# A change to a kernel

A Trainium2 kernel in Tile. Each change is traced through the code before it is run; then its result is given, and at the end why.

## The kernel

This version passes the check below. Parts that the changes do not touch are left out, as marked.

~~~python
from contextlib import ExitStack
import numpy as np
import concourse.bass as bass
import concourse.tile as tile
from concourse import mybir
from concourse.masks import make_identity
from concourse._compat import with_exitstack
F32 = mybir.dt.float32
AF = mybir.ActivationFunctionType
ALU = mybir.AluOpType
AX = mybir.AxisListType
PSUM = bass.MemoryType.PSUM
DRAM = bass.MemoryType.DRAM
B, H, W, C = 8, 56, 56, 192
NT = H * W
HC = 96
TT = 392
NTT = NT // TT
# ... lines 19 to 24 left out
HEADS, HD, WN = 6, 32, 49
C2 = 384
EXP = 768
NPAIR = H // 2
NB = NPAIR + 3
ZP = 2 * W + 1
WS = 64
OP = 2 * WS
# ... lines 33 to 38 stand in the diff
_VECS = [
# ... lines 40 to 46 stand in the diff
NV = 0
for _n, _k in _VECS:
    VOFF[_n] = NV
    NV += _k
def _reversed(ap):
    dims = [list(d) for d in ap.ap]
    step, num = dims[-1]
    return bass.AP(ap.tensor, ap.offset + (num - 1) * step, dims[:-1] + [[-step, num]])
@with_exitstack
def kernel_body(ctx: ExitStack, tc: tile.TileContext, a: dict, out: bass.AP):
    nc = tc.nc
    nimg = a["x"].shape[0]
    const = ctx.enter_context(tc.tile_pool(name="const", bufs=1))
    dram = ctx.enter_context(tc.tile_pool(name="dram", bufs=1, space=DRAM))
    def load_image(b):
        t = big.tile([HC, 2, NT], F32, tag="big", name=f"x_{b}")
# ... lines 63 to 65 left out
    def load_halves(pool, src, name):
        t = pool.tile([128, 3, NH], F32, name=name)
        for s in range(2):
            nc.sync.dma_start(
                t[64 * s:64 * s + 64], src.rearrange("(j p) n -> p j n", p=64)[:, :, s * NH:(s + 1) * NH]
            )
        return t
    def resident(name, eng=nc.sync, pool=const):
        t = pool.tile(list(a[name].shape), F32, name=name + "_sb", bufs=1)
        eng.dma_start(t, a[name])
        return t
    vecs = resident("vecs")
    gmath = resident("gmath")
    def vec(name, i=0, rows=128):
        o = VOFF[name] + i
        return vecs[0:rows, o:o + 1]
    ident = const.tile([128, 128], F32, name="ident")
    make_identity(nc, ident)
    ones = const.tile([128, 128], F32, name="ones")
# ... lines 85 to 92 stand in the diff
    nc.gpsimd.memset(eps6, 1e-6)
    lsb = const.tile([128, 3], F32, name="lsb")
    nc.vector.tensor_tensor(
        lsb, vecs[:, VOFF["b1"]:VOFF["b1"] + 3], vecs[:, VOFF["ls"]:VOFF["ls"] + 3], ALU.mult
    )
    toep = [dram.tile([NSUB, 64, W, 64], F32, name=f"toep{i}") for i in range(2)]
    qvw = [dram.tile([NSUB, W, H, 64], F32, name=f"qvw{b}") for b in range(nimg)]
    qvh = [dram.tile([NSUB, NT, 64], F32, name=f"qvh{b}") for b in range(nimg)]
    x1 = [dram.tile([C, NT], F32, name=f"x1_{b}") for b in range(nimg)]
    bmask = dram.tile([8, 128, 3 * 4 * 2 * WN], F32, name="bmask")
# ... lines 103 to 108 stand in the diff
        mv = pool.tile([HC, 2, 2], F32, name="gn_mv")
        for k in range(2):
            for t in range(NTT):
                nc.vector.bn_stats(st[:, k, t, :], x[:, k, bass.ts(t, TT)])
            nc.vector.bn_aggr(mv[:, k, :], st[:, k].rearrange("p t s -> p (t s)"))
        gm = psum.tile([HC, 2], F32, name="gn_ps", tag="gn_ps", bufs=1)
        nc.tensor.matmul(gm, gmat, mv[:, :, 0], start=True, stop=True)
        mean = pool.tile([HC, 2], F32, name="gn_mean")
        nc.vector.tensor_copy(mean, gm)
        d = pool.tile([HC, 2], F32, name="gn_d")
        nc.vector.tensor_tensor(d, mv[:, :, 0], mean, ALU.subtract)
        nc.vector.tensor_tensor(d, d, d, ALU.mult)
        nc.vector.tensor_tensor(d, d, mv[:, :, 1], ALU.add)
        gv = psum.tile([HC, 2], F32, name="gn_ps2", tag="gn_ps", bufs=1)
        nc.tensor.matmul(gv, gmat, d, start=True, stop=True)
        sc = pool.tile([HC, 2], F32, name="gn_sc")
        nc.scalar.activation(sc, gv, AF.Sqrt, bias=eps5[0:HC])
        nc.vector.reciprocal(sc, sc)
# ... lines 127 to 153 stand in the diff
        vps = psum.tile([128, 2, 512], F32, name="ln_var", tag="ln_var", bufs=1)
        for t in range(NTT):
            g, j = divmod(t, 2)
            xs = X[:, :, bass.ts(t, TT)]
            mp = psum.tile([P, TT], F32, name="ln_mean", tag="ln_b", bufs=2)
            for k in range(NC):
                nc.tensor.matmul(mp, mean_w, X[:, k, bass.ts(t, TT)], start=(k == 0), stop=(k == NC - 1))
            nc.vector.tensor_tensor(xs, xs, mp.unsqueeze(1).to_broadcast([P, NC, TT]), ALU.subtract)
            sq = pool.tile([P, NC, TT], F32, name="ln_sq", bufs=2)
            nc.scalar.activation(sq, xs, AF.Square)
            for k in range(NC):
                nc.tensor.matmul(
                    vps[32 * g:32 * g + 32, j, 0:TT], mean_w[:, 0:32], sq[:, k, :],
                    start=(k == 0), stop=(k == NC - 1),
                )
        rs = pool.tile([128, 2, TT], F32, name="ln_rs", bufs=1)
        nc.scalar.activation(rs, vps[:, :, 0:TT], AF.Sqrt, bias=eps)
        nc.vector.reciprocal(rs, rs)
        for t in range(NTT):
            g, j = divmod(t, 2)
            xs = X[:, :, bass.ts(t, TT)]
            bp = psum.tile([P, TT], F32, name="ln_rstd", tag="ln_b", bufs=2)
            nc.tensor.matmul(
# ... lines 177 to 182 stand in the diff
        nc.scalar.dma_start(pos, a["pos"])
        wsT = pool.tile([32, 2, 3, 32], F32, name="wsT", bufs=1)
        nc.scalar.dma_start(wsT, a["wsT"])
        woT = pool.tile([32, 2, D1], F32, name="woT", bufs=1)
        nc.scalar.dma_start(woT, a["woT"])
        so = VOFF["slope"]
        pw = pool.tile([128, 5, 56], F32, name="pw", bufs=1)
# ... lines 190 to 201 left out
        dec = pool.tile([128, 5, 111], F32, name="dec", bufs=1)
        nc.vector.tensor_copy(dec[:, :, 55:111], pw)
        nc.vector.tensor_copy(_reversed(dec[:, :, 0:55]), pw[:, :, 1:56])
        for i in range(2):
# ... lines 206 to 208 left out
            for l in range(3):
                nc.vector.tensor_scalar_max(h, h, 0.0)
                ps = psum.tile([128, 2, 512], F32, name="hps", tag="qv")
# ... lines 212 to 237 left out
    def build_bias_mask(psum):
        with tc.tile_pool(name="bm", bufs=2) as pool:
            rev = pool.tile([WN, WN], F32, name="rev", bufs=1)
# ... lines 241 to 256 left out
            for g in range(8):
                mk = pool.tile([128, 4, WN], F32, name="mk")
                nc.gpsimd.memset(mk, 0.0)
                for r in range(2):
                    nc.gpsimd.dma_start(mk[64 * r:64 * r + WN], mask[g, r])
                bm = pool.tile([128, 3, 4, 2, WN], F32, name="bmt")
                for h in range(HEADS):
                    nc.vector.tensor_tensor(
# ... lines 265 to 271 stand in the diff
        gn_stats_halves(x, pool, psum, sc, sh)
# ... lines 273 to 278 stand in the diff
                ns = slice(n * D1 // 2, (n + 1) * D1 // 2)
                ps = [psum.tile([2 * W, 2, 512], F32, name=f"qv{s}", tag="qv") for s in range(2)]
                for which in range(2):
                    for j in range(3):
                        for s in range(2):
                            nc.tensor.matmul(
                                ps[s][:, which, 0:D1 // 2], xn[64 * s:64 * s + 64, j, bass.ts(i, 2 * W)],
                                w_qv[64 * s:64 * s + 64, j, which, ns], start=(j == 0), stop=(j == 2),
                            )
                for s in range(2):
                    act = pool.tile([2 * W, 2, D1 // 2], F32, name="act", bufs=4)
                    nc.vector.tensor_tensor(act, ps[s][:, :, 0:D1 // 2], b_qv[:, :, ns], ALU.add)
                    nc.scalar.activation(act, act, AF.Silu)
                    nc.vector.tensor_tensor(qv[:, s, ns], act[:, 0], act[:, 1], ALU.mult)
            for s in range(2):
                h0 = H // 2 * s + 2 * i
                nc.sync.dma_start(
                    qvh[b][:, h0 * W:(h0 + 2) * W].rearrange("s t d -> t s d"),
                    qv[:, s].rearrange("t (s d) -> t s d", d=64),
                )
                for r in range(2):
                    nc.sync.dma_start(
# ... lines 301 to 308 stand in the diff
        xn = pool.tile([128, 3, NH], F32, name="xn0", bufs=1)
        for j in range(3):
            nc.vector.tensor_scalar(
                xn[:, j], x[:, j], scsh[:, b, 0, j:j + 1], scsh[:, b, 1, j:j + 1], ALU.mult, ALU.add
            )
        for g, (chunks, subs) in enumerate(PASSES):
# ... lines 315 to 318 left out
            for t, s in enumerate(subs):
# ... lines 320 to 325 left out
                for d0 in range(0, nd, 8):
# ... lines 327 to 333 left out
                    dst = o[0:rows, :, nd * t + d0:nd * t + d0 + 8]
                    src = op[0:rows].rearrange("p d h -> p h d")
# ... lines 336 to 344 left out
                    ps = psum.tile([128, 2, 512], F32, name="pj", bufs=1)
# ... lines 346 to 380 left out
    def layer1(x, b):
        with ExitStack() as st:
            pool = st.enter_context(tc.tile_pool(name=f"l1_{b}", bufs=2))
            xn = big.tile([HC, 2, NT], F32, tag="big", name=f"xn1_{b}")
            with tc.tile_pool(name=f"l1a_{b}", bufs=2, space=PSUM) as psum:
# ... lines 386 to 389 left out
            psum = st.enter_context(tc.tile_pool(name=f"l1p_{b}", bufs=2, space=PSUM))
# ... lines 391 to 399 left out
            for g in range(8):
                bm = pool.tile([128, 3, 8 * WN], F32, name="bm")
# ... lines 402 to 455 left out
                mx = pool.tile([128, 24], F32, name="mx")
# ... lines 457 to 464 left out
                for i in range(6):
                    tp = psum.tile([WN, 4, 128], F32, name="et_ps", tag="et")
# ... lines 467 to 486 left out
                for k in range(2):
                    ps = psum.tile([HC, 7, W], F32, name="pr", tag="mm")
                    pf = ps.rearrange("p h w -> p (h w)")
                    for m in range(2):
                        nc.tensor.matmul(
                            pf, w_proj[:, m, k * HC:(k + 1) * HC], oa[:, m].rearrange("p h w -> p (h w)"),
                            start=(m == 0), stop=(m == 1),
                        )
                    for dr, sr, dcol, scol in rolled(g):
                        xs = xo[:, k, sr, scol]
# ... lines 497 to 608 stand in the diff
            pool = st.enter_context(tc.tile_pool(name="cv", bufs=2))
            psum = st.enter_context(tc.tile_pool(name="cvp", bufs=3, space=PSUM))
            for g in range(C // CG):
                cs = slice(g * CG, g * CG + CG)
                wt = pool.tile([ZP, CG, BAND], F32, name="wt")
                for r in range(2):
                    nc.sync.dma_start(
                        wt[r * W:(r + 1) * W],
                        bass.AP(band.tensor, band.offset + (2 * g * CG + r) * BL, [[1, W], [2 * BL, CG], [1, BAND]]),
                    )
                nc.sync.dma_start(wt[2 * W:ZP].rearrange("p c n -> p (c n)"), row[g:g + 1])
                zc = pool.tile([ZP, nimg, CG, NB], F32, name="zc")
# ... lines 621 to 623 left out
                yc = pool.tile([OP, nimg, CG, NPAIR], F32, name="yc")
                for c4 in range(0, CG, 4):
                    ps = psum.tile([OP, 2, 512], F32, name="cps")
                    for i in range(4):
                        dst = ps[:, i // 2, 256 * (i % 2):256 * (i % 2) + nimg * NPAIR]
# ... lines 629 to 634 left out
                    for j in range(2):
                        src = ps[:, j].rearrange("p (i z) -> p i z", i=2)[:, :, 0:nimg * NPAIR]
                        src = src.rearrange("p i (b n) -> p b i n", n=NPAIR)
                        dst = yc[:, :, c4 + 2 * j:c4 + 2 * j + 2]
                        if j == 0:
                            nc.vector.tensor_copy(dst, src)
                        else:
                            nc.scalar.copy(dst, src)
                for b in range(nimg):
                    nc.sync.dma_start(yd[b][:, cs], yc[:, b])
    def layer3_out(b, pool, psum):
# ... lines 646 to 668 stand in the diff
            yt = pool.tile([OP, 4, 3, 2, 64], F32, name="yt3")
            for i in range(ni):
                for s in range(2):
                    n = PH * s + i0 + i
                    nc.vector.tensor_scalar(
                        yt[:, i, :, s], yl[:, :, n].rearrange("p (j c) -> p j c", j=3),
                        rs[:, n:n + 1], mr[:, n:n + 1], ALU.mult, ALU.add,
                    )
            for j in range(3):
                tp = psum.tile([128, 4, OP], F32, name="tp3")
# ... lines 679 to 682 left out
                src = tp[:, 0:ni].rearrange("p i (s w) -> p i s w", s=2)
                dims = [list(z) for z in src.ap]
                src = bass.AP(
# ... lines 686 to 688 left out
                dst = y[:, j, 2 * W * i0:2 * W * (i0 + ni)].rearrange("p (i s w) -> p i s w", s=2, w=W)
                nc.scalar.activation(dst, src, AF.Identity, bias=vec("be3", j), scale=vec("g3", j))
        for t in range(NTH):
            ts = bass.ts(t, TT)
            hid = pool.tile([128, 6, 2, TT], F32, name="hid")
            for m in range(6):
                ps = psum.tile([128, 2, 512], F32, name="ph")
# ... lines 696 to 702 left out
            for j in range(3):
                ps = psum.tile([128, TT], F32, name="po3")
# ... lines 705 to 712 left out
                xs = x[:, j, ts]
                nc.vector.tensor_tensor(xs, xs, z, ALU.add)
            for s in range(2):
                o0 = s * NH + t * TT
                nc.sync.dma_start(
                    out[b].rearrange("(j p) n -> p j n", p=64)[:, :, o0:o0 + TT], x[64 * s:64 * s + 64, :, ts]
                )
    scsh = const.tile([128, nimg, 2, 3], F32, name="scsh")
    with ExitStack() as st:
        pool = st.enter_context(tc.tile_pool(name="qv", bufs=2))
        psum = st.enter_context(tc.tile_pool(name="qvp", bufs=4, space=PSUM))
        w_qv = resident("w_qv", nc.scalar, pool)
# ... lines 725 to 739 stand in the diff
        pool = st.enter_context(tc.tile_pool(name="mix", bufs=2))
        psum = st.enter_context(tc.tile_pool(name="mixp", bufs=2, space=PSUM))
        w_p = resident("w_p", nc.gpsimd, pool)
        w_o = resident("w_o", nc.gpsimd, pool)
        ops = [psum.tile([128, 8, H], F32, name=f"op{k}", bufs=1) for k in range(2)]
        for op in ops:
            nc.vector.memset(op, 0.0)
        for b in range(nimg):
# ... lines 748 to 768 stand in the diff
        w1 = resident("w1", nc.gpsimd, pool)
        for b in range(nimg):
            layer3_out(b, pool, psum)
def _lay_out(inp):
    f = {k: np.asarray(v) for k, v in inp.items()}
    def cols(v, p, n):
        o = np.zeros((128, n), np.float32)
        v = np.concatenate([v, np.zeros(p * n - v.size, np.float32)])
        o[:p] = v.reshape(n, p).T
        return o
    def both(v):
        return np.tile(v.reshape(3, 64).T, (2, 1))
    l0 = lambda n: f["L0_conv_" + n]
    l1 = lambda n: f["L1_conv_" + n]
    l2 = lambda n: f["L2_conv_" + n]
    l3 = lambda n: f["L3_conv_" + n]
    v = {
        "p_b": cols(l0("p_b"), 128, 5), "slope": cols(l0("slope").reshape(-1)[DPERM], 128, 5),
        "bo1": cols(l0("t1_bo")[DPERM], 128, 5), "bo2": cols(l0("t2_bo")[DPERM], 128, 5), "o_b": both(l0("o_b")),
# ... lines 788 to 796 stand in the diff
    for i in (1, 2):
        v[f"m{i}_w0"] = cols(l0(f"t{i}_w0").reshape(-1), 32, 1)
        v[f"m{i}_b0"] = cols(l0(f"t{i}_b0"), 32, 1)
        v[f"m{i}_bs"] = cols(l0(f"t{i}_bs").reshape(-1), 32, 3)
    band = np.zeros((C, 2, BL), np.float32)
    for r in range(2):
        for n in range(8):
            i = 2 * (n // 2) + r - n % 2
            if 0 <= i < 7:
                at = BAND - 1 - WS * n
# ... lines 807 to 812 stand in the diff
    w_o = np.concatenate([l0("o_w").T, np.zeros((64, C), np.float32)])
    twice = lambda w: np.tile(w.reshape((3, 64) + w.shape[1:]).swapaxes(0, 1), (2,) + (1,) * w.ndim)
    group = np.arange(C) // 6
    gmath = np.where(group[:, None] == group, 1.0 / 12.0, 0.0).reshape(3, 64, 3, 64).transpose(1, 0, 2, 3)
    return {k: np.ascontiguousarray(z) for k, z in {
        "band": band, "band_b": band_b.reshape(C // CG, -1),
        "x": f["x"].reshape(-1, 2, NH, 3, 64).transpose(0, 1, 4, 3, 2).reshape(-1, 128, 3, NH),
        "vecs": np.concatenate([v[n] for n, _ in _VECS], axis=1),
        "gmat": np.kron(np.eye(16), np.full((6, 6), 1.0 / 6.0)).astype(np.float32),
        "pos": np.broadcast_to(np.where(lag >= 0, lag, -56 - lag), (32, 111)).astype(np.float32),
        "rev49": np.eye(WN, dtype=np.float32)[::-1],
        "gmath": np.tile(gmath, (2, 1, 1, 2)).astype(np.float32),
        "w_p": twice(l0("p_w").T), "w_qv": twice(np.stack([l0("q_w").T[:, DPERM], l0("v_w").T[:, DPERM]], axis=1)),
        "b_qv": np.concatenate([l0("q_b")[DPERM], l0("v_b")[DPERM]]),
        "w_o": blocks(w_o),
        "wsT": np.stack([l0("t1_ws"), l0("t2_ws")]).transpose(3, 0, 1, 2),
# ... lines 829 to 835 stand in the diff
    import concourse.bacc as _bacc
    from concourse.bass_utils import run_bass_kernel_spmd as _run
    nc = _bacc.Bacc("TRN2", target_bir_lowering=False, num_devices=1)
    laid = _lay_out(inputs)
    arrays, args = {}, {}
    for name, v in laid.items():
        arrays[f"in_{name}_dram"] = v
        args[name] = nc.dram_tensor(f"in_{name}_dram", v.shape, F32, kind="ExternalInput").ap()
# ... lines 844 to 849 left out
~~~

## The check

Each version is built for the chip and then run in the instruction-level simulator with its race detector on. The run must end, and the outputs must be finite and agree with the reference within bounds. A version can fail by a data race, a semaphore race, a deadlock, NaN or inf, wrong values, a read of memory that it has not written, or a refusal by the build. The simulator fills memory that was never written with NaN and refuses most reads of bytes that still belong to an earlier tile. Tile gives a tile its slot at its first write; tiles of one tag take their slots in the order in which the code first writes them, while other ready work may be reordered; a deadlock over slots is found when the kernel is built.

## Change 1, to the kernel above

~~~diff
--- before.py
+++ after.py
@@ -33,6 +33,10 @@
 BAND = 4 * OP
 BL = BAND + 56
 CG = 16
+P2 = NPAIR + 1
+R2 = P2 + 1
+CG2 = 16
+BL2 = 3 * 128
 NH = NT // 2
 NTH = NH // TT
 PH = NPAIR // 2
@@ -40,7 +44,7 @@
     ("p_b", 5), ("slope", 5), ("bo1", 5), ("bo2", 5), ("o_b", 3),
     ("m1_w0", 1), ("m1_b0", 1), ("m1_bs", 3), ("m2_w0", 1), ("m2_b0", 1), ("m2_bs", 3),
     ("g1", 2), ("be1", 2), ("bq", 2), ("bk", 2), ("bpr", 2),
-    ("b_in", 3), ("cw", 27), ("g2", 3), ("be2", 3), ("b_out", 2),
+    ("g2", 3), ("be2", 3), ("b_out", 3),
     ("g3", 3), ("be3", 3), ("b0", 6), ("b1", 3), ("ls", 3),
 ]
 VOFF = {}
@@ -85,8 +89,6 @@
     nc.gpsimd.memset(ones, 1.0)
     mean192 = const.tile([HC, HC], F32, name="mean192")
     nc.gpsimd.memset(mean192, 1.0 / C)
-    mean384 = const.tile([128, 128], F32, name="mean384")
-    nc.gpsimd.memset(mean384, 1.0 / C2)
     eps5 = const.tile([128, 1], F32, name="eps5")
     nc.gpsimd.memset(eps5, 1e-5)
     eps6 = const.tile([128, 1], F32, name="eps6")
@@ -103,6 +105,9 @@
     zd = [dram.tile([2 * W, C, NB], F32, name=f"zd{b}") for b in range(nimg)]
     yd = [dram.tile([OP, C, NPAIR], F32, name=f"yd{b}") for b in range(nimg)]
     ones_d = dram.tile([1, nimg * CG * NB], F32, name="ones_d")
+    x2 = [dram.tile([C, NT], F32, name=f"x2_{b}") for b in range(nimg)]
+    pd = [dram.tile([128, C2, P2], F32, name=f"pd{b}") for b in range(nimg)]
+    md = [dram.tile([2 * W, C2, NPAIR], F32, name=f"md{b}") for b in range(nimg)]
     xd = [dram.tile([C, NT], F32, name=f"xd{b}") for b in range(nimg)]
     def gn_stats(x, pool, psum):
         st = pool.tile([HC, 2, NTT, 6], F32, name="gn_st")
@@ -127,27 +132,35 @@
         sh = pool.tile([HC, 2], F32, name="gn_sh")
         nc.vector.scalar_tensor_tensor(sh, mean, -1.0, sc, ALU.mult, ALU.mult)
         return sc, sh
-    def gn_stats_halves(x, pool, psum, sc, sh):
-        st = pool.tile([128, 3, NTH, 6], F32, name="gh_st")
+    def gn_stats_halves(x, pool, psum, sc, sh, ptag="qv"):
+        n = x.shape[2]
+        nt = -(-n // 512)
+        st = pool.tile([128, 3, nt, 6], F32, name="gh_st")
         mv = pool.tile([128, 3, 2], F32, name="gh_mv")
         for j in range(3):
-            for t in range(NTH):
-                nc.vector.bn_stats(st[:, j, t, :], x[:, j, bass.ts(t, TT)])
+            for t in range(nt):
+                nc.vector.bn_stats(st[:, j, t, :], x[:, j, bass.ts(t, n // nt)])
             nc.vector.bn_aggr(mv[:, j, :], st[:, j].rearrange("p t s -> p (t s)"))
         def over_groups(v, name):
-            ps = psum.tile([128, 2, 512], F32, name=name, tag="qv")[:, 0, 0:3]
+            ps = psum.tile([128, 2, 512], F32, name=name, tag=ptag)[:, 0, 0:3]
             for j in range(3):
                 ks = [k for k in range(3) if abs(j - k) < 2]
                 for k in ks:
                     nc.tensor.matmul(ps[:, j:j + 1], gmath[:, k, j, :], v[:, k:k + 1], start=(k == ks[0]), stop=(k == ks[-1]))
             return ps
         mean = pool.tile([128, 3], F32, name="gh_mean")
-        nc.vector.tensor_copy(mean, over_groups(mv[:, :, 0], "gh_m"))
+        nc.vector.tensor_scalar(mean, over_groups(mv[:, :, 0], "gh_m"), n / NH, None, ALU.mult)
         d = pool.tile([128, 3], F32, name="gh_d")
         nc.vector.tensor_tensor(d, mv[:, :, 0], mean, ALU.subtract)
         nc.vector.tensor_tensor(d, d, d, ALU.mult)
         nc.vector.tensor_tensor(d, d, mv[:, :, 1], ALU.add)
-        nc.scalar.activation(sc, over_groups(d, "gh_v"), AF.Sqrt, bias=eps5)
+        if n == NH:
+            nc.scalar.activation(sc, over_groups(d, "gh_v"), AF.Sqrt, bias=eps5)
+        else:
+            z = pool.tile([128, 3], F32, name="gh_z")
+            nc.vector.scalar_tensor_tensor(z, mean, 1.0 - n / NH, mean, ALU.mult, ALU.mult)
+            nc.vector.scalar_tensor_tensor(z, over_groups(d, "gh_v"), n / NH, z, ALU.mult, ALU.add)
+            nc.scalar.activation(sc, z, AF.Sqrt, bias=eps5)
         nc.vector.reciprocal(sc, sc)
         nc.vector.scalar_tensor_tensor(sh, mean, -1.0, sc, ALU.mult, ALU.mult)
     def center_and_scale(X, P, NC, mean_w, eps, pool, psum):
@@ -177,6 +190,25 @@
                 bp, ones[32 * g:32 * g + 1, 0:P], rs[32 * g:32 * g + 1, j, :], start=True, stop=True
             )
             nc.vector.tensor_tensor(xs, xs, bp.unsqueeze(1).to_broadcast([P, NC, TT]), ALU.mult)
+    def ln_rows(yl, P, nch, eps, pool):
+        st = pool.tile([P, NPAIR, 6], F32, name="ln_st")
+        for n in range(NPAIR):
+            nc.vector.bn_stats(st[:, n], yl[:, :, n])
+        mean = pool.tile([P, NPAIR], F32, name="ln_mean")
+        nc.vector.tensor_tensor(mean, st[:, :, 1], st[:, :, 4], ALU.add)
+        d = pool.tile([P, NPAIR], F32, name="ln_d")
+        nc.vector.tensor_tensor(d, st[:, :, 1], st[:, :, 4], ALU.subtract)
+        nc.vector.tensor_tensor(d, d, d, ALU.mult)
+        var = pool.tile([P, NPAIR], F32, name="ln_var")
+        nc.vector.tensor_tensor(var, st[:, :, 2], st[:, :, 5], ALU.add)
+        nc.vector.tensor_scalar(var, var, 1.0 / nch, None, ALU.mult)
+        nc.vector.scalar_tensor_tensor(var, d, 0.25, var, ALU.mult, ALU.add)
+        rs = pool.tile([P, NPAIR], F32, name="ln_rs")
+        nc.scalar.activation(rs, var, AF.Sqrt, bias=eps[0:P])
+        nc.vector.reciprocal(rs, rs)
+        mr = pool.tile([P, NPAIR], F32, name="ln_mr")
+        nc.vector.scalar_tensor_tensor(mr, mean, -0.5, rs, ALU.mult, ALU.mult)
+        return rs, mr
     def toeplitz_rows(psum, pool):
         coef = dram.tile([2, D1, 112], F32, name="coef")
         pos = pool.tile([32, 111], F32, name="pos", bufs=1)
@@ -265,7 +297,7 @@
                         bm[:, h % 3, :, h // 3, :], mk, bt[:, h:h + 1, :].to_broadcast([128, 4, WN]), ALU.add
                     )
                 nc.gpsimd.dma_start(bmask[g], bm.rearrange("p a b c d -> p (a b c d)"))
-    def layer0_qv(b, pool, psum, w_qv, b_qv, between):
+    def layer0_in(b, pool, psum):
         x = pool.tile([128, 3, NH], F32, name="x0")
         nc.sync.dma_start(x, a["x"][b])
         sc, sh = scsh[:, b, 0], scsh[:, b, 1]
@@ -273,6 +305,8 @@
         xn = pool.tile([128, 3, NH], F32, name="xn0")
         for j in range(3):
             nc.vector.tensor_scalar(xn[:, j], x[:, j], sc[:, j:j + 1], sh[:, j:j + 1], ALU.mult, ALU.add)
+        return xn
+    def layer0_qv(b, xn, pool, psum, w_qv, b_qv, between):
         for i in range(PH):
             qv = pool.tile([2 * W, 2, D1], F32, name="qv", bufs=3)
             for n in range(2):
@@ -301,8 +335,8 @@
                         qvw[b][:, :, h0 + r].rearrange("s w d -> w s d"),
                         qv[r * W:(r + 1) * W, s].rearrange("w (s d) -> w s d", d=64),
                     )
-            if between and i % 4 == 2:
-                between.pop(0)()
+            if i in between:
+                between[i]()
     def layer0_mix(b, pool, psum, ops, w_p, w_o):
         x = pool.tile([128, 3, NH], F32, name="x0")
         nc.sync.dma_start(x, a["x"][b])
@@ -497,112 +531,173 @@
                         nc.vector.scalar_tensor_tensor(
                             xs, ps[:, dr, dcol], vec("bpr", k, HC), xs, ALU.add, ALU.add
                         )
-    def layer2(x, b):
+    def layer2_in(b, pool, psum, w_in, b_in):
+        x = pool.tile([128, 3, R2, W], F32, name="x2")
+        nc.gpsimd.memset(x[0:64, :, 0], 0.0)
+        nc.gpsimd.memset(x[64:128, :, R2 - 3:R2], 0.0)
+        src = x2[b].rearrange("(j p) (h w) -> p j h w", p=64, w=W)
+        nc.sync.dma_start(x[0:64, :, 1:R2], src[:, :, 0:R2 - 1])
+        nc.sync.dma_start(x[64:128, :, 0:R2 - 3], src[:, :, R2 - 1:H])
+        sc = pool.tile([128, 3], F32, name="sc2")
+        sh = pool.tile([128, 3], F32, name="sh2")
+        gn_stats_halves(x.rearrange("p j h w -> p j (h w)"), pool, psum, sc, sh, "pin")
+        xn = pool.tile([128, 3, R2, 64], F32, name="xn2")
+        nc.gpsimd.memset(xn[:, :, :, W:64], 0.0)
+        for j in range(3):
+            nc.vector.tensor_scalar(
+                xn[:, j, :, 0:W], x[:, j], sc[:, j:j + 1], sh[:, j:j + 1], ALU.mult, ALU.add
+            )
+        nc.gpsimd.memset(xn[0:64, :, 0, 0:W], 0.0)
+        nc.gpsimd.memset(xn[64:128, :, R2 - 3:R2, 0:W], 0.0)
+        pt = pool.tile([128, C2, P2], F32, name="pt")
+        nh = R2 // 2
+        for i in range(nh):
+            ns = 2 if i + nh < P2 else 1
+            ps = psum.tile([128, 2, 512], F32, name="pin")
+            for j in range(3):
+                for s in range(ns):
+                    nc.tensor.matmul(
+                        ps[:, s, 0:C2], xn[64 * s:64 * s + 64, j, 2 * i:2 * i + 2].rearrange("p h w -> p (h w)"),
+                        w_in[64 * s:64 * s + 64, j], start=(j == 0), stop=(j == 2),
+                    )
+            v = 0 if i == 0 else 2 if i + nh == P2 - 1 else 1
+            dims = [list(z) for z in pt.ap]
+            dst = bass.AP(pt.tensor, pt.offset + i, [dims[0], [nh, ns], [P2, C2]])
+            nc.vector.tensor_tensor(dst, ps[:, 0:ns, 0:C2], b_in[:, v, 0:ns], ALU.add)
+        nc.sync.dma_start(pd[b], pt)
+    def layer2_mix():
+        band = a["band2"]
         with ExitStack() as st:
-            pool = st.enter_context(tc.tile_pool(name=f"l2_{b}", bufs=1))
-            psum = st.enter_context(tc.tile_pool(name=f"l2p_{b}", bufs=2, space=PSUM))
-            sc, sh = gn_stats(x, pool, psum)
-            xn = big.tile([HC, 2, NT], F32, tag="big", name=f"xn2_{b}")
-            for k in range(2):
-                nc.vector.tensor_scalar(xn[:, k], x[:, k], sc[:, k:k + 1], sh[:, k:k + 1], ALU.mult, ALU.add)
-            dec = pool.tile([128, H, W], F32, name="scan_c")
-            nc.gpsimd.memset(dec, 0.6)
+            pool = st.enter_context(tc.tile_pool(name="mx", bufs=2))
+            psum = st.enter_context(tc.tile_pool(name="mxp", bufs=2, space=PSUM))
+            ema = resident("ema", nc.gpsimd, pool)
+            NG = nimg * NPAIR
+            dec = pool.tile([128, CG2 * nimg, NPAIR], F32, name="dec2", bufs=1)
+            nc.gpsimd.memset(dec, 0.36)
             nc.gpsimd.memset(dec[:, :, 0:1], 0.0)
-            dec = dec.rearrange("p h w -> p (h w)")
-            mixed = pool.tile([128, 3, NT], F32, name="mixed")
+            dec = dec.rearrange("p c n -> p (c n)")
+            for g in range(C2 // CG2):
+                cs = slice(g * CG2, (g + 1) * CG2)
+                wt = pool.tile([128, CG2, 256], F32, name="wt2")
+                nc.sync.dma_start(
+                    wt, bass.AP(band.tensor, band.offset + g * CG2 * BL2, [[1, 128], [BL2, CG2], [1, 256]])
+                )
+                zc = pool.tile([128, nimg, CG2, P2], F32, name="zc2")
+                for b in range(nimg):
+                    nc.sync.dma_start(zc[:, b], pd[b][:, cs])
+                loc = pool.tile([128, CG2, NG], F32, name="loc")
+                fwd = pool.tile([128, CG2, NG], F32, name="fwd")
+                bwd = pool.tile([128, CG2, NG], F32, name="bwd")
+                for c4 in range(0, CG2, 4):
+                    ps = psum.tile([128, 2, 512], F32, name="cv2")
+                    for i in range(4):
+                        dst = ps[:, i // 2, NG * (i % 2):NG * (i % 2 + 1)].rearrange("p (b n) -> p b n", n=NPAIR)
+                        for q in range(2):
+                            nc.tensor.matmul(
+                                dst, wt[:, c4 + i, 128 * q:128 * q + 128], zc[:, :, c4 + i, q:q + NPAIR],
+                                start=(q == 0), stop=(q == 1),
+                            )
+                    nc.scalar.copy(
+                        loc[:, c4:c4 + 4].rearrange("p (j i) z -> p j (i z)", j=2), ps[:, :, 0:2 * NG]
+                    )
+                for h in range(2):
+                    hs = slice(h * CG2 // 2, (h + 1) * CG2 // 2)
+                    f = lambda z: z[:, hs].rearrange("p c z -> p (c z)")
+                    d = dec[:, 0:CG2 // 2 * NG]
+                    nc.vector.tensor_tensor_scan(f(fwd), d, f(loc), 0.0, ALU.mult, ALU.add)
+                    nc.vector.tensor_tensor_scan(
+                        _reversed(f(bwd)), d, _reversed(f(loc)), 0.0, ALU.mult, ALU.add
+                    )
+                yc = pool.tile([2 * W, nimg, CG2, NPAIR], F32, name="yc2")
+                for c4 in range(0, CG2, 4):
+                    ps = psum.tile([2 * W, 2, 512], F32, name="mx2")
+                    for i in range(2):
+                        for k, z in enumerate((loc, fwd, bwd)):
+                            nc.tensor.matmul(
+                                ps[:, i, 0:2 * NG], ema[:, k],
+                                z[:, c4 + 2 * i:c4 + 2 * i + 2].rearrange("p c z -> p (c z)"),
+                                start=(k == 0), stop=(k == 2),
+                            )
+                    for i in range(2):
+                        src = ps[:, i, 0:2 * NG].rearrange("p (c b n) -> p b c n", c=2, n=NPAIR)
+                        dst = yc[:, :, c4 + 2 * i:c4 + 2 * i + 2]
+                        if i == 0:
+                            nc.vector.tensor_copy(dst, src)
+                        else:
+                            nc.scalar.copy(dst, src)
+                for b in range(nimg):
+                    nc.sync.dma_start(md[b][:, cs], yc[:, b])
+    def layer2_out(b, pool, psum, w_out):
+        ml = pool.tile([2 * W, C2, NPAIR], F32, name="ml")
+        nc.sync.dma_start(ml, md[b])
+        x = load_halves(pool, x2[b], "x2o")
+        rs, mr = ln_rows(ml, 2 * W, C2, eps5, pool)
+        y = pool.tile([128, 3, NT], F32, name="y2", bufs=1)
+        for n0 in range(0, NPAIR, 4):
+            yt = pool.tile([2 * W, 4, C2], F32, name="yt2")
+            for i in range(4):
+                n = n0 + i
+                if i % 2 == 0:
+                    nc.vector.tensor_scalar(yt[:, i], ml[:, :, n], rs[:, n:n + 1], mr[:, n:n + 1], ALU.mult, ALU.add)
+                else:
+                    nc.scalar.activation(yt[:, i], ml[:, :, n], AF.Identity, bias=mr[:, n:n + 1], scale=rs[:, n:n + 1])
             for m in range(3):
-                pad = pool.tile([128, H + 2, W + 2], F32, name="pad")
-                nc.gpsimd.memset(pad[:, 0:1, :], 0.0)
-                nc.gpsimd.memset(pad[:, H + 1:H + 2, :], 0.0)
-                nc.gpsimd.memset(pad[:, 1:H + 1, 0:1], 0.0)
-                nc.gpsimd.memset(pad[:, 1:H + 1, W + 1:W + 2], 0.0)
-                for t in range(NTT):
-                    ps = psum.tile([128, 7, W], F32, name="pin", tag="pj")
-                    for k in range(2):
+                tp = psum.tile([128, 4, 2 * W], F32, name="tp2")
+                for i in range(4):
+                    nc.tensor.transpose(tp[:, i], yt[:, i, 128 * m:128 * m + 128], ident[0:2 * W, 0:2 * W])
+                nc.scalar.activation(
+                    y[:, m, 2 * W * n0:2 * W * (n0 + 4)], tp.rearrange("p i n -> p (i n)"), AF.Identity,
+                    bias=vec("be2", m), scale=vec("g2", m),
+                )
+        for t in range(NTH):
+            for j in range(3):
+                ps = psum.tile([128, TT], F32, name="po2")
+                for m in range(3):
+                    for s in range(2):
                         nc.tensor.matmul(
-                            ps.rearrange("p h w -> p (h w)"), w_in[:, k, m * 128:(m + 1) * 128],
-                            xn[:, k, bass.ts(t, TT)], start=(k == 0), stop=(k == 1),
+                            ps[64 * s:64 * s + 64], w_out[:, m, 64 * j:64 * j + 64],
+                            y[:, m, s * NH + t * TT:s * NH + (t + 1) * TT], start=(m == 0), stop=(m == 2),
                         )
-                    nc.scalar.activation(
-                        pad[:, 7 * t + 1:7 * t + 8, 1:W + 1], ps, AF.Identity, bias=vec("b_in", m)
-                    )
-                loc = mixed[:, m, :]
-                loc3 = loc.rearrange("p (h w) -> p h w", w=W)
-                for tap in range(9):
-                    i, j = divmod(tap, 3)
-                    win = pad[:, i:i + H, j:j + W]
-                    wt = vec("cw", 9 * m + tap)
-                    if tap == 0:
-                        nc.vector.tensor_scalar(loc3, win, wt, None, ALU.mult)
-                    else:
-                        nc.vector.scalar_tensor_tensor(loc3, win, wt, loc3, ALU.mult, ALU.add)
-                acc = pool.tile([128, NT], F32, name="acc")
-                tmp = pool.tile([128, NT], F32, name="tmp")
-                col = pool.tile([128, NT], F32, name="col")
-                nc.scalar.copy(
-                    col.rearrange("p (w h) -> p w h", h=H), loc.rearrange("p (h w) -> p w h", w=W)
-                )
-                nc.vector.tensor_tensor_scan(acc, dec, loc, 0.0, ALU.mult, ALU.add)
-                nc.vector.tensor_tensor_scan(_reversed(tmp), dec, _reversed(loc), 0.0, ALU.mult, ALU.add)
-                nc.vector.tensor_tensor(acc, acc, tmp, ALU.add)
-                acc3 = acc.rearrange("p (h w) -> p h w", w=W)
-                for rev in range(2):
-                    d = _reversed if rev else (lambda z: z)
-                    tmp = pool.tile([128, NT], F32, name="tmp")
-                    nc.vector.tensor_tensor_scan(d(tmp), dec, d(col), 0.0, ALU.mult, ALU.add)
-                    nc.vector.tensor_tensor(acc3, acc3, tmp.rearrange("p (w h) -> p h w", h=H), ALU.add)
-                nc.vector.scalar_tensor_tensor(loc, acc, 0.25 * 0.4, loc, ALU.mult, ALU.add)
-            with tc.tile_pool(name=f"l2n_{b}", bufs=1) as lp:
-                center_and_scale(mixed, 128, 3, mean384, eps5[:, 0:1], lp, psum)
-            for t in range(NTT):
-                for m in range(3):
-                    ms = mixed[:, m, bass.ts(t, TT)]
-                    nc.scalar.activation(ms, ms, AF.Identity, bias=vec("be2", m), scale=vec("g2", m))
+                xs = x[:, j, bass.ts(t, TT)]
+                nc.vector.scalar_tensor_tensor(xs, ps, vec("b_out", j), xs, ALU.add, ALU.add)
+        for s in range(2):
+            nc.sync.dma_start(
+                xd[b].rearrange("(j p) n -> p j n", p=64)[:, :, s * NH:(s + 1) * NH], x[64 * s:64 * s + 64]
+            )
+    def layer3_in(b, pool, psum):
+        x = pool.tile([HC, 2, NT], F32, name="x3i")
+        nc.sync.dma_start(x, xd[b].rearrange("(k p) n -> p k n", p=HC))
+        sc, sh = gn_stats(x, pool, psum)
+        zp = pool.tile([HC, 2, NT + 2 * W], F32, name="zp", bufs=1)
+        nc.gpsimd.memset(zp[:, :, 0:W], 0.0)
+        nc.gpsimd.memset(zp[:, :, W + NT:], 0.0)
+        for k in range(2):
+            nc.vector.tensor_scalar(
+                zp[:, k, W:W + NT], x[:, k], sc[:, k:k + 1], sh[:, k:k + 1], ALU.mult, ALU.add
+            )
+        zt = pool.tile([2 * W, C, NB], F32, name="zt")
+        nc.gpsimd.memset(zt[:, :, 0:1], 0.0)
+        nc.gpsimd.memset(zt[:, :, NB - 1:NB], 0.0)
+        for g, b0 in enumerate(range(0, NPAIR + 1, 4)):
+            n = min(4, NPAIR + 1 - b0)
+            tp = psum.tile([2 * W, 2, 512], F32, name="zps")
+            for i in range(n):
                 for k in range(2):
-                    ps = psum.tile([HC, TT], F32, name="po2", tag="pj")
-                    for m in range(3):
-                        nc.tensor.matmul(
-                            ps, w_out[:, m, k * HC:(k + 1) * HC], mixed[:, m, bass.ts(t, TT)],
-                            start=(m == 0), stop=(m == 2),
-                        )
-                    xs = x[:, k, bass.ts(t, TT)]
-                    nc.vector.scalar_tensor_tensor(xs, ps, vec("b_out", k, HC), xs, ALU.add, ALU.add)
-    def layer3_in(x, b):
-        with ExitStack() as st:
-            pool = st.enter_context(tc.tile_pool(name=f"l3_{b}", bufs=2))
-            psum = st.enter_context(tc.tile_pool(name=f"l3p_{b}", bufs=2, space=PSUM))
-            nc.sync.dma_start(xd[b].rearrange("(k p) n -> p k n", p=HC), x)
-            sc, sh = gn_stats(x, pool, psum)
-            zp = pool.tile([HC, 2, NT + 2 * W], F32, name="zp", bufs=1)
-            nc.gpsimd.memset(zp[:, :, 0:W], 0.0)
-            nc.gpsimd.memset(zp[:, :, W + NT:], 0.0)
-            for k in range(2):
-                nc.vector.tensor_scalar(
-                    zp[:, k, W:W + NT], x[:, k], sc[:, k:k + 1], sh[:, k:k + 1], ALU.mult, ALU.add
-                )
-            zt = pool.tile([2 * W, C, NB], F32, name="zt")
-            nc.gpsimd.memset(zt[:, :, 0:1], 0.0)
-            nc.gpsimd.memset(zt[:, :, NB - 1:NB], 0.0)
-            for g, b0 in enumerate(range(0, NPAIR + 1, 4)):
-                n = min(4, NPAIR + 1 - b0)
-                tp = psum.tile([2 * W, 2, 512], F32, name="zps")
-                for i in range(n):
-                    for k in range(2):
-                        t0 = 2 * W * (b0 + i)
-                        nc.tensor.transpose(
-                            tp[:, i // 2, C * (i % 2) + HC * k:C * (i % 2) + HC * (k + 1)],
-                            zp[:, k, t0:t0 + 2 * W], ident[0:HC, 0:HC],
-                        )
-                if n == 4:
-                    src = tp[:, :, 0:2 * C].rearrange("p j (i c) -> p c j i", i=2)
-                    dst = zt[:, :, 1 + b0:5 + b0].rearrange("p c (j i) -> p c j i", i=2)
-                else:
-                    src, dst = tp[:, 0, 0:C], zt[:, :, 1 + b0]
-                if g % 2 == 0:
-                    nc.vector.tensor_copy(dst, src)
-                else:
-                    nc.scalar.copy(dst, src)
-            nc.sync.dma_start(zd[b], zt)
+                    t0 = 2 * W * (b0 + i)
+                    nc.tensor.transpose(
+                        tp[:, i // 2, C * (i % 2) + HC * k:C * (i % 2) + HC * (k + 1)],
+                        zp[:, k, t0:t0 + 2 * W], ident[0:HC, 0:HC],
+                    )
+            if n == 4:
+                src = tp[:, :, 0:2 * C].rearrange("p j (i c) -> p c j i", i=2)
+                dst = zt[:, :, 1 + b0:5 + b0].rearrange("p c (j i) -> p c j i", i=2)
+            else:
+                src, dst = tp[:, 0, 0:C], zt[:, :, 1 + b0]
+            if g % 2 == 0:
+                nc.vector.tensor_copy(dst, src)
+            else:
+                nc.scalar.copy(dst, src)
+        nc.sync.dma_start(zd[b], zt)
     def convolve():
         band, row = a["band"], a["band_b"]
         with ExitStack() as st:
@@ -646,23 +741,7 @@
         yl = pool.tile([OP, C, NPAIR], F32, name="yl")
         nc.sync.dma_start(yl, yd[b])
         x = load_halves(pool, xd[b], "x3")
-        st = pool.tile([OP, NPAIR, 6], F32, name="st3")
-        for n in range(NPAIR):
-            nc.vector.bn_stats(st[:, n], yl[:, :, n])
-        mean = pool.tile([OP, NPAIR], F32, name="mean3")
-        nc.vector.tensor_tensor(mean, st[:, :, 1], st[:, :, 4], ALU.add)
-        d = pool.tile([OP, NPAIR], F32, name="d3")
-        nc.vector.tensor_tensor(d, st[:, :, 1], st[:, :, 4], ALU.subtract)
-        nc.vector.tensor_tensor(d, d, d, ALU.mult)
-        var = pool.tile([OP, NPAIR], F32, name="var3")
-        nc.vector.tensor_tensor(var, st[:, :, 2], st[:, :, 5], ALU.add)
-        nc.vector.tensor_scalar(var, var, 1.0 / C, None, ALU.mult)
-        nc.vector.scalar_tensor_tensor(var, d, 0.25, var, ALU.mult, ALU.add)
-        rs = pool.tile([OP, NPAIR], F32, name="rs3")
-        nc.scalar.activation(rs, var, AF.Sqrt, bias=eps6[0:OP])
-        nc.vector.reciprocal(rs, rs)
-        mr = pool.tile([OP, NPAIR], F32, name="mr3")
-        nc.vector.scalar_tensor_tensor(mr, mean, -0.5, rs, ALU.mult, ALU.mult)
+        rs, mr = ln_rows(yl, OP, C, eps6, pool)
         y = pool.tile([128, 3, NH], F32, name="y3")
         for i0 in range(0, PH, 4):
             ni = min(4, PH - i0)
@@ -725,15 +804,20 @@
         b_qv = pool.tile([2 * W, 2, D1], F32, name="b_qv", bufs=1)
         nc.scalar.dma_start(b_qv.rearrange("p a d -> p (a d)"), a["b_qv"].partition_broadcast(2 * W))
         tz = st.enter_context(tc.tile_pool(name="tz", bufs=2))
-        layer0_qv(0, pool, psum, w_qv, b_qv, [])
+        xn = layer0_in(0, pool, psum)
         blocks = toeplitz_rows(psum, tz)
         build_bias_mask(psum)
         with tc.tile_pool(name="one", bufs=1) as p1:
             one = p1.tile([1, nimg * CG * NB], F32, name="one")
             nc.gpsimd.memset(one, 1.0)
             nc.gpsimd.dma_start(ones_d, one)
-        for b in range(1, nimg):
-            layer0_qv(b, pool, psum, w_qv, b_qv, blocks)
+        for b in range(nimg):
+            between = {i: blocks.pop(0) for i in (1, 7, 12) if blocks}
+            ahead = []
+            if b + 1 < nimg:
+                between[4] = lambda: ahead.append(layer0_in(b + 1, pool, psum))
+            layer0_qv(b, xn, pool, psum, w_qv, b_qv, between)
+            xn = ahead[0] if ahead else None
         for block in blocks:
             block()
     with ExitStack() as st:
@@ -748,21 +832,38 @@
             layer0_mix(b, pool, psum, ops, w_p, w_o)
     with ExitStack() as st:
         early = st.enter_context(tc.tile_pool(name="early", bufs=1))
-        big = st.enter_context(tc.tile_pool(name="big", bufs=2))
-        gmat, w_qkv, w_proj, w_in, w_out = (
-            resident(n, nc.gpsimd, early) for n in ("gmat", "w_qkv", "w_proj", "w_in", "w_out")
-        )
+        big = st.enter_context(tc.tile_pool(name="big", bufs=3))
+        gmat, w_qkv, w_proj = (resident(n, nc.gpsimd, early) for n in ("gmat", "w_qkv", "w_proj"))
         vbias = early.tile([WN, 2, C], F32, name="vbias")
         for r in range(2):
             nc.gpsimd.dma_start(vbias[:, r, :], a["b_v"].partition_broadcast(WN))
         x_next = load_image(0)
         for b in range(nimg):
             x = x_next
-            layer1(x, b)
-            layer2(x, b)
             if b + 1 < nimg:
                 x_next = load_image(b + 1)
-            layer3_in(x, b)
+            layer1(x, b)
+            nc.sync.dma_start(x2[b].rearrange("(k p) n -> p k n", p=HC), x)
+    with ExitStack() as st:
+        pool = st.enter_context(tc.tile_pool(name="l2i", bufs=2))
+        psum = st.enter_context(tc.tile_pool(name="l2ip", bufs=4, space=PSUM))
+        w_in = resident("w_in", nc.gpsimd, pool)
+        b_in = resident("b_in", nc.gpsimd, pool)
+        for b in range(nimg):
+            layer2_in(b, pool, psum, w_in, b_in)
+    layer2_mix()
+    with ExitStack() as st:
+        pool = st.enter_context(tc.tile_pool(name="l2o", bufs=2))
+        psum = st.enter_context(tc.tile_pool(name="l2op", bufs=2, space=PSUM))
+        w_out = resident("w_out", nc.gpsimd, pool)
+        for b in range(nimg):
+            layer2_out(b, pool, psum, w_out)
+    with ExitStack() as st:
+        pool = st.enter_context(tc.tile_pool(name="l3i", bufs=2))
+        psum = st.enter_context(tc.tile_pool(name="l3ip", bufs=2, space=PSUM))
+        gmat = resident("gmat", nc.gpsimd, pool)
+        for b in range(nimg):
+            layer3_in(b, pool, psum)
     convolve()
     with tc.tile_pool(name="l3o", bufs=2) as pool, tc.tile_pool(name="l3op", bufs=2, space=PSUM) as psum:
         w0 = resident("w0", nc.gpsimd, pool)
@@ -788,9 +889,7 @@
         "g1": cols(l1("gamma"), HC, 2), "be1": cols(l1("beta"), HC, 2),
         "bq": cols(l1("b_qkv")[0:C], HC, 2), "bk": cols(l1("b_qkv")[C:2 * C], HC, 2),
         "bpr": cols(l1("b_proj"), HC, 2),
-        "b_in": cols(l2("b_in"), 128, 3),
-        "cw": l2("conv_w").reshape(3, 128, 9).transpose(1, 0, 2).reshape(128, 27),
-        "g2": cols(l2("ln_g"), 128, 3), "be2": cols(l2("ln_b"), 128, 3), "b_out": cols(l2("b_out"), HC, 2),
+        "g2": cols(l2("ln_g"), 128, 3), "be2": cols(l2("ln_b"), 128, 3), "b_out": both(l2("b_out")),
         "g3": both(l3("ln_gamma")), "be3": both(l3("ln_beta")),
         "b0": cols(l3("b0"), 128, 6), "b1": both(l3("b1")), "ls": both(l3("gamma")),
     }
@@ -807,6 +906,22 @@
                 band[:, r, at - 3:at + 4] = l3("dw_kernel")[i, :, 0, :].T
     band_b = np.zeros((C, BAND), np.float32)
     band_b[:, 3 * OP:] = l3("dw_bias")[:, None]
+    band2 = np.zeros((C2, BL2), np.float32)
+    for i in range(3):
+        band2[:, 126 + 64 * i:129 + 64 * i] = l2("conv_w")[:, 0, i]
+    at = 127 - (64 * np.arange(2)[:, None] + np.arange(W))
+    eye, near = np.eye(W), 0.6 ** np.abs(np.arange(W)[:, None] - np.arange(W))
+    ema = np.zeros((128, 3, 2, W))
+    for r in range(2):
+        for s in range(2):
+            back = 0.6 ** (s - r)
+            ema[at[r], 0, s] = (1.1 * eye + 0.1 * near) if r == s else -eye / 6.0
+            ema[at[r], 1, s] = 0.1 * back * eye
+            ema[at[r], 2, s] = 0.1 / back * eye
+    b_in = np.zeros((2, 64, 3, 2, C2), np.float32)
+    b_in[:, 0:W] = l2("b_in")
+    b_in[0, :, 0, 0] = 0.0
+    b_in[1, :, 2, 1] = 0.0
     lag = 55 - np.arange(111)
     halves = lambda w: w.reshape(2, HC, -1).transpose(1, 0, 2)
     blocks = lambda w: w.reshape(-1, 128, w.shape[-1]).transpose(1, 0, 2)
@@ -829,7 +944,8 @@
         "woT": np.stack([l0("t1_wo").T[:, DPERM], l0("t2_wo").T[:, DPERM]], axis=1),
         "w_qkv": halves(l1("w_qkv")), "w_proj": halves(l1("w_proj")), "b_v": l1("b_qkv")[2 * C:],
         "rel": l1("rel_table")[::-1].T, "mask": l1("mask_matrix"),
-        "w_in": halves(l2("W_in")), "w_out": blocks(l2("W_out")),
+        "w_in": twice(l2("W_in")), "b_in": b_in.reshape(128, 3, 2, C2), "band2": band2,
+        "ema": ema.reshape(128, 3, 2 * W).astype(np.float32), "w_out": blocks(l2("W_out")),
         "w0": twice(l3("w0")), "w1": blocks(l3("w1")),
     }.items()}
 def kernel(**inputs):
~~~

### Trace

1. The hunks, in order.
 - Constants: P2=29, R2=30, CG2=16, BL2=384. `_VECS` loses `b_in` and `cw`, and `b_out` widens to 3. `mean384` goes.
 - New DRAM tiles: `x2`, `pd` [128,384,29] and `md` [112,384,28].
 - `gn_stats_halves` takes any width and a PSUM tag.
 - `ln_rows` is factored out of `layer3_out`.
 - `layer0_qv` is split: `layer0_in` runs ahead, and `between` becomes a dict.
 - `layer2` becomes `layer2_in`, `layer2_mix` and `layer2_out`, joined through DRAM. `layer3_in` loads `xd`.
 - The driver: `big` gets 3 slots, and `gmat` is loaded a second time.
 - The host adds `band2`, `ema`, `b_in` and a new `w_in` layout.

2. `gn_stats_halves`, layer 0: n=1568, nt=4, width 392, factor 1.0, so nothing moves. Layer 2: n=30*56=1680, nt=4, width 420, and 4*420=1680. Does the padding bias the statistics? Half 0 holds one zero row plus image rows 0–28. Half 1 holds rows 29–55 plus three zero rows. That is 60 rows for 56 real ones, and k=1680/1568=60/56. The mean is k times the averaged padded mean. The variance is k*avg(d)+(1-k)*mean², which is what the two `scalar_tensor_tensor` lines form. The second takes one PSUM input and one SBUF input, which VectorE allows.

3. Layer 0 schedule: `between = {i: blocks.pop(0) for i in (1, 7, 12) if blocks}` with i running to 13, so all three fire; any left over would go to `for block in blocks`. The lambda reads `b` late, but it is called inside the same iteration, at i=4. `xn0` has two slots: image b in use and image b+1 written at i=4. Image b+2 is written one trip later, after the last read of image b. At i=4 `layer0_in` takes its `qv` PSUM slots between finished trips, so no cycle arises.

4. `big` first writes run x_0, x_1, xn1_0, x_2, xn1_1. The fourth needs a slot whose last user (`layer1(0)` and the `x2[0]` store) stands earlier in the code, so no slot cycle. The third slot adds 25,088 B while `w_in` and `w_out` leave (5,376 B). The layer 1 pool's other tiles are left out, so this total cannot be formed.

5. `layer2_in` coverage of `x`: `x[0:64,:,0]` and `x[64:128,:,27:30]` are memset; rows 1–29 and 0–26 come by DMA. Every element is written before `bn_stats`. `xn` columns 56–63 are zeroed, and the padding rows are zeroed again after the affine, which would otherwise leave `sh` there.

6. `layer2_in` pairs, nh=15. With s=0, tile rows 2i and 2i+1 are image rows 2i-1 and 2i, pair i. With s=1 they are rows 29+2i and 30+2i, pair i+15.
 - Trip 0: pairs 0 and 15. Trip 13: pairs 13 and 28, rows 55 and 56. Trip 14: 29<29 fails, ns=1, pair 14.
 - All 29 columns of `pt` are written, through offset i, step 15 over s and step 29 over channels.
 - Bias variant 0 zeroes row -1 (`b_in[0, :, 0, 0]`) and variant 2 zeroes row 56 (`b_in[1, :, 2, 1]`); variant 2 is chosen at i=13. Pad columns have zero bias, so `pd` is zero there.
 - The two row tiles (partitions 0–63 and 64–127) write `ps[:,0]` and `ps[:,1]`, separate 2 KiB banks. The Trainium skill's PSUM page says different row tiles must not access the same bank at the same time; these do not. Four slots of two banks fill all eight, the statistics sharing tag `pin`.

7. Convolution: `wt[p,c,n]=band2[c,p+n]`, largest index 127+255=382<384. With output m=127-(64r+w), the index is 127+64(r_in+2q-r)+(w_in-w). The input row minus the output row is 2q-1+r_in-r, so the row tap is right, and `126 + 64*i` plus dw+1 selects the column tap. Does another column alias? An alias needs a column distance of at least 62; real columns give at most 55, and columns past 55 hold zero. Pad outputs are finite and meet zero rows in `ema`. Group i=0 ends (q=1) before i=1 starts in its bank, so clearing the bits costs nothing.

8. Scans: `dec` has period 28 and 0 at n=0. `d` covers 8*224=1792, matching each half. Reversed, the zero falls at n=27. The decay of 0.36 advances two rows. For s=0, r=1 forward, the needed term is (F-loc)/0.6, and the table has 0.1/0.6 with -1/6 on `loc`. For s=1, r=0 it is 0.6F. Backward mirrors this: 0.6 for s=0, r=1, and (B-loc)/0.6 for s=1, r=0. The diagonal 1.1·eye+0.1·near counts the centre twice for the row scans plus `loc` once. It equals the removed `0.25 * 0.4` sum.

9. Space in `layer2_mix`: 1344+14336+32768+29696+86016+28672=192,832 B, with roughly 7 KB of printed constants, against about 208 KiB. `layer2_in` holds about 189,312 B plus small tiles, similar. PSUM in the mix: `cv2` and `mx2`, two banks times two slots each, eight banks.

10. `layer2_out`: `ln_rows` uses 384 elements per row and the half means as before. `tp` is 4*112*4=1792 B, one bank; seven trips of 448 columns fill `y`. In `po2` two groups are open together in one bank, interleaved over m and s. Does the second `start` spoil the first? They lie on partitions 0–63 and 64–127. The skill's PSUM page gives the cleared region as bank times written quadrants and calls groups in different quadrants independent; these are disjoint column tiles. `b_out` is now in `both` layout, matching `vec("b_out", j)`.

11. Handoffs: `x2`, `pd`, `md` and `xd` are pool tiles stored before they are loaded in code order, so Tile orders each load after its store. `gmat` is rebound before `layer3_in` calls `gn_stats`. No printed caller of `mean384`, `vec("b_in")` or `vec("cw")` is left.

12. Host: `twice` gives `w_in` (128,3,384); `ema[at[r],0,s]` is 56×56. `conv_w[:, 0, i]` needs shape (384,1,3,3), consistent with the old 3×128×9 reshape, though the shape itself is not printed.

13. Weighing: no fault follows from the printed lines. The riskiest access is the interleaved `po2` accumulation, closed by the quadrant split `ps[64 * s:64 * s + 64]`. Remaining doubt rests on unseen layer 1 space and the `conv_w` shape. The forecast is that the version passes.

Verdict before the run: it passes the check (chance of passing: 86 in 100).

### Result

The version passed the check. It also gave the right result on a Trainium2 chip.

## Why change 1 passed

A near version deadlocked:

~~~text
DeadlockException: Deadlock detected!
Tile xn1_0_17667 (needed by I-17706, InstTensorScalarPtr from kernel.py::422) is waiting for a slot of tag 'big' of pool 'big' (bufs=2); all of that tag's slots are held by x_0_17658, x_1_17661.
Tile bm_18226 (needed by I-18227, InstDMACopy from kernel.py::436) is waiting for a slot of tag 'bm' (without tag= or offset=, a tile's tag is its name) of pool 'l1_0' (bufs=2); all of that tag's slots are held by bm_17806, bm_18016.
If the tiles on a line above must be live at the same time, raise bufs= for their tag or give some of them another tag.
  line 961, in kernel: with tile.TileContext(nc) as tc:
~~~

From that version to this one:

~~~diff
--- before.py
+++ after.py
@@ -833,5 +833,5 @@
     with ExitStack() as st:
         early = st.enter_context(tc.tile_pool(name="early", bufs=1))
-        big = st.enter_context(tc.tile_pool(name="big", bufs=2))
+        big = st.enter_context(tc.tile_pool(name="big", bufs=3))
         gmat, w_qkv, w_proj = (resident(n, nc.gpsimd, early) for n in ("gmat", "w_qkv", "w_proj"))
         vbias = early.tile([WN, 2, C], F32, name="vbias")
~~~

The place most easily broken is the tag `big`. The change moves `x_next = load_image(b + 1)` ahead of `layer1(x, b)`, so the tag's first writes run x_0, x_1, xn1_0. All three are live together: `layer1` makes xn1_0 from x_0 and adds its result into x_0, which is then stored to `x2`; x_1 is needed only on the next trip. `tc.tile_pool(name="big", bufs=3)` gives each a slot. On later trips x_2 takes the place of x_0 or xn1_0, whose last uses stand earlier in the code.

The near version differs only in `bufs=2`. Its message says that xn1_0 waits while "all of that tag's slots are held by x_0_17658, x_1_17661". x_0 cannot be released before `layer1(0)`, which needs xn1_0, nor x_1 before `layer1(1)`. The second line, `bm` in pool `l1_0`, is likely a consequence: the two loaded `bm` tiles wait for work behind xn1_0.

The earlier kernel needed only two slots because its load stood after `layer1(x, b)` and `layer2(x, b)`. The deciding rule, that a slot goes at first write in code order, comes from the check's description and the message. The near version deadlocks at build, so no program of it reaches a chip; this version passed there.

The trace in hindsight. The forecast was right. Step 4 decided it: it lists the order x_0, x_1, xn1_0, x_2, xn1_1 and tests reuse with three slots, though it does not say that the third write already fails with two.

Step 13 names "The riskiest access is the interleaved `po2` accumulation", a judgement that no run here tests; the near run shows that the slot count of `big` was a point as easily broken, which step 13 does not weigh. Step 7's "at least 62" should be 63, since taps sit at 127+64i with offsets -1 to 1; real columns differ by at most 55, so its conclusion stands.

Steps 4, 9 and 12 left open layer 1 space, small tiles and the shape of `conv_w`; the pass settles that the kernel fits and the values agree. Step 3's "all three fire" rests on the left-out length of `blocks`.

To carry over. When a prefetch is moved ahead of the work on the current tile, list the tag's first writes in code order and count the tiles live together, the callee's own tiles of that tag included, against `bufs`.
